# A change to a kernel

A Trainium2 kernel in Tile for eight cores. Each change is traced through the code before it is run; then its result is given, and at the end why.

## The inputs

From the reference program:

~~~python
kernel_name = 'mk_sandwich_d1_jaxref_r4_0dc602'
_drawn_inputs = setup_float32
def setup_float32(seed: int=0):
    np.random.seed(seed)
    _w = jnp.asarray
    def _L0_attn_setup():
        import jax, jax.numpy as jnp
        import numpy as np
        D_MODEL = 256
        NUM_HEADS = 16
        D_K = D_MODEL // NUM_HEADS
        B, S = (4, 512)
        key = jax.random.key(0)
        k1, k2, k3 = jax.random.split(key, 3)
        x = jax.random.normal(k1, (B, S, D_MODEL), dtype=jnp.float32)
        w_qkv = jax.random.normal(k2, (3, NUM_HEADS, D_K, D_MODEL), dtype=jnp.float32) / np.sqrt(D_MODEL)
        w_o = jax.random.normal(k3, (D_MODEL, D_MODEL), dtype=jnp.float32) / np.sqrt(D_MODEL)
        return {'x': x, 'w_qkv': w_qkv, 'w_o': w_o}
    _L0_attn_in = _L0_attn_setup()
    def _L0_ffn_setup():
        import jax, jax.numpy as jnp
        import numpy as np
        D_MODEL, D_FF, RANK = (256, 1024, 64)
        B, S = (4, 1024)
        key = jax.random.key(0)
        ks = jax.random.split(key, 7)
        return {'x': jax.random.normal(ks[0], (B, S, D_MODEL), dtype=jnp.float32), 'U1': jax.random.normal(ks[1], (D_MODEL, RANK), dtype=jnp.float32) * 0.02, 'V1': jax.random.normal(ks[2], (RANK, D_FF), dtype=jnp.float32) * 0.02, 'b1': jnp.zeros((D_FF,), dtype=jnp.float32), 'U2': jax.random.normal(ks[3], (D_FF, RANK), dtype=jnp.float32) * 0.02, 'V2': jax.random.normal(ks[4], (RANK, D_MODEL), dtype=jnp.float32) * 0.02, 'b2': jnp.zeros((D_MODEL,), dtype=jnp.float32)}
    _L0_ffn_in = _L0_ffn_setup()
    _d = {'L0_attn_x': _L0_attn_in['x'], 'L0_attn_w_qkv': _L0_attn_in['w_qkv'], 'L0_attn_w_o': _L0_attn_in['w_o'], 'L0_ffn_U1': _L0_ffn_in['U1'], 'L0_ffn_V1': _L0_ffn_in['V1'], 'L0_ffn_b1': _L0_ffn_in['b1'], 'L0_ffn_U2': _L0_ffn_in['U2'], 'L0_ffn_V2': _L0_ffn_in['V2'], 'L0_ffn_b2': _L0_ffn_in['b2']}
    _x0 = _d['L0_attn_x']
    _d['L0_attn_x'] = jax.random.normal(jax.random.fold_in(jax.random.key(0), 1), (8, 1024, 256), dtype=_x0.dtype)
    del _x0
    return _d
def setup_float32(seed=0):
    import zlib
    import numpy as np
    out = dict(_drawn_inputs(seed))
    spreads = {'L0_ffn_b1': (0.0, 0.1), 'L0_ffn_b2': (0.0, 0.1)}
    factors = {'L0_ffn_U1': 3.59, 'L0_ffn_V1': 3.605}
    for name, (base, spread) in spreads.items():
        noise = np.random.default_rng([zlib.crc32(name.encode()), seed]).standard_normal(out[name].shape)
        drawn = base * np.exp(spread * noise) if base else spread * noise
        out[name] = jnp.asarray(drawn.astype(out[name].dtype))
    for name, factor in factors.items():
        out[name] = (out[name] * factor).astype(out[name].dtype)
    return out
def setup_inputs():
    return {k: jnp.asarray(v).astype(jnp.bfloat16) for k, v in setup_float32(0).items()}
~~~

## The kernel

This version passes the check below.

~~~python
from concourse import mybir
import concourse.bass as bass
from concourse.masks import make_identity
FP = mybir.dt.float32
BF = mybir.dt.bfloat16
AF = mybir.ActivationFunctionType
ALU = mybir.AluOpType
EPS = 1e-5
NCH = 4
CW = 256
def input_shard_spec():
    return {"L0_attn_x": (("core_a", "core_b", "hbm"), None, None)}
def kernel(tc, ins, outs):
    nc = tc.nc
    out = outs[0]
    x_d = ins["L0_attn_x"][0].rearrange("(c t p) m -> c p t m", c=NCH, p=128)
    wqkv_d = ins["L0_attn_w_qkv"].rearrange("q h k m -> (q h k) m").rearrange("(r p) m -> p r m", p=128)
    with tc.sbuf_pool(name="const", bufs=1) as cp, \
         tc.sbuf_pool(name="work", bufs=2) as wp, \
         tc.sbuf_pool(name="ptp", bufs=8) as ptp, \
         tc.psum_pool(name="scp", bufs=3) as scp, \
         tc.psum_pool(name="avp", bufs=1) as avp, \
         tc.psum_pool(name="msp", bufs=1) as msp:
        xs = [cp.tile([128, 2, 256], BF, name=f"x{c}") for c in range(NCH)]
        wq_sb = cp.tile([128, 6, 256], BF, name="wq_sb")
        wo_sb = cp.tile([128, 2, 256], BF, name="wo_sb")
        u1 = cp.tile([128, 2, 64], BF, name="u1")
        v1 = cp.tile([65, 1024], BF, name="v1")
        u2 = cp.tile([128, 8, 64], BF, name="u2")
        v2 = cp.tile([65, 256], BF, name="v2")
        nc.sync.dma_start(out=xs[0][:], in_=x_d[0])
        nc.scalar.dma_start(out=wq_sb[:], in_=wqkv_d)
        for c in range(1, NCH):
            nc.sync.dma_start(out=xs[c][:], in_=x_d[c])
        nc.sync.dma_start(out=wo_sb[:], in_=ins["L0_attn_w_o"].rearrange("(r p) d -> p r d", p=128))
        nc.sync.dma_start(out=u1[:], in_=ins["L0_ffn_U1"].rearrange("(c p) r -> p c r", p=128))
        nc.sync.dma_start(out=v1[0:64, :], in_=ins["L0_ffn_V1"][:, :])
        nc.sync.dma_start(out=v1[64:65, :], in_=ins["L0_ffn_b1"][:].unsqueeze(0))
        nc.sync.dma_start(out=u2[:], in_=ins["L0_ffn_U2"].rearrange("(c p) r -> p c r", p=128))
        nc.sync.dma_start(out=v2[0:64, :], in_=ins["L0_ffn_V2"][:, :])
        nc.sync.dma_start(out=v2[64:65, :], in_=ins["L0_ffn_b2"][:].unsqueeze(0))
        warm = cp.tile([128, 512], BF, name="warm")
        nc.vector.memset(warm[:], 0.0)
        ident = cp.tile([128, 128], BF, name="ident")
        make_identity(nc, ident[:])
        nhalf = cp.tile([128, 2], FP, name="nhalf")
        nc.gpsimd.memset(nhalf[:], -0.5)
        wqk = cp.tile([128, 2, 4, 2, 4, 32], BF, name="wqk")
        nc.gpsimd.memset(wqk[:], 0.0)
        wv = cp.tile([128, 2, 256], BF, name="wv")
        woT = cp.tile([128, 2, 256], BF, name="woT")
        va = cp.tile([128, 8, 16, 17], BF, name="va")
        nc.gpsimd.memset(va[:], 1.0)
        xT = [cp.tile([128, 2, CW], BF, name=f"xT{c}") for c in range(NCH)]
        qT = [cp.tile([128, 4, CW], BF, name=f"qT{c}") for c in range(NCH)]
        kT = [cp.tile([128, 4, CW], BF, name=f"kT{c}") for c in range(NCH)]
        x1 = [cp.tile([128, 2, 256], FP, name=f"x1_{c}") for c in range(NCH)]
        nmr = [cp.tile([128, 2], FP, name=f"nmr{c}") for c in range(NCH)]
        res = [cp.tile([128, 2, 256], BF, name=f"res{c}") for c in range(NCH)]
        pT1 = [cp.tile([65, CW], BF, name=f"pT1_{c}") for c in range(NCH)]
        qf = [cp.tile([65, CW], BF, name=f"qf_{c}") for c in range(NCH)]
        for c in range(NCH):
            nc.gpsimd.memset(pT1[c][64:65, :], 1.0)
            nc.gpsimd.memset(qf[c][64:65, :], 1.0)
        every = [cp.tile([128, 8, 512], BF, name=f"ev{c}") for c in range(NCH)]
        def stats(src, tag):
            st = wp.tile([128, 2, 6], FP, name="st" + tag)
            mv = wp.tile([128, 2, 2], FP, name="mv" + tag)
            ve = wp.tile([128, 2], FP, name="ve" + tag)
            rs = wp.tile([128, 2], FP, name="rs" + tag)
            for t in range(2):
                nc.vector.bn_stats(st[:, t, :], src[t])
                nc.vector.bn_aggr(mv[:, t, :], st[:, t, :])
            nc.vector.tensor_scalar(ve[:], mv[:, :, 1], EPS, None, op0=ALU.add)
            nc.gpsimd.tensor_tensor(rs[:], ve[:], nhalf[:], op=ALU.pow)
            return mv, rs
        def ln_T(src, dst, tag):
            mv, rs = stats(src, tag)
            xn = wp.tile([128, 2, 256], BF, name="xn" + tag)
            for t in range(2):
                nc.vector.tensor_scalar(xn[:, t, :], src[t], mv[:, t, 0:1], rs[:, t:t + 1],
                                        op0=ALU.subtract, op1=ALU.mult)
            yield
            ps = msp.tile([128, 2, 256], BF, name="ms")
            for mc in range(2):
                for t in range(2):
                    nc.tensor.transpose(ps[:, mc, t * 128:(t + 1) * 128], xn[:, t, mc * 128:(mc + 1) * 128], ident[:])
            nc.vector.tensor_copy(dst[:], ps[:])
            yield
        def wtrans(r):
            ps = scp.tile([128, 2, 1024], BF, name="sc")[:, 0, 0:256].rearrange("p (c d) -> p c d", c=2)
            for mc in range(2):
                nc.tensor.transpose(ps[:, mc, :], wq_sb[:, r, mc * 128:(mc + 1) * 128], ident[:])
            if r < 4:
                qk, half = r // 2, r % 2
                dst = wqk[:, qk, half * 2:half * 2 + 2, :, :, 0:16].rearrange("p i c s d -> p (c s) i d")
                src = ps.rearrange("p c (s i d) -> p (c s) i d", i=2, d=16)
            else:
                dst = wv[:, :, (r - 4) * 128:(r - 3) * 128]
                src = ps
            if r % 2 == 0:
                nc.scalar.copy(dst, src)
            else:
                nc.vector.tensor_copy(dst, src)
        def prep(c):
            yield from ln_T([xs[c][:, t, :] for t in range(2)], xT[c], "a")
            n = 0
            for qk, dst in ((0, qT[c]), (1, kT[c])):
                big = scp.tile([128, 4, CW], FP, name="sc") if c == 0 else None
                for hp in range(2):
                    ps = big[:, hp * 2:hp * 2 + 2, :] if c == 0 else msp.tile([128, 2, CW], FP, name="ms")[:]
                    for t in range(2):
                        T = hp * 2 + t
                        for mc in range(2):
                            nc.tensor.matmul(ps[:, t, :], lhsT=wqk[:, qk, T, mc, :, :].rearrange("p s d -> p (s d)"),
                                             rhs=xT[c][:, mc, :], start=(mc == 0), stop=(mc == 1))
                    if c == 0 and hp == 0:
                        nc.scalar.copy(dst[:, hp * 2:hp * 2 + 2, :], ps)
                    else:
                        nc.vector.tensor_copy(dst[:, hp * 2:hp * 2 + 2, :], ps)
                    yield
            ps = msp.tile([128, 2, 256], FP, name="ms")
            for t in range(2):
                for mc in range(2):
                    nc.tensor.matmul(ps[:, t, :], lhsT=xT[c][:, mc, t * 128:(t + 1) * 128], rhs=wv[:, mc, :],
                                     start=(mc == 0), stop=(mc == 1))
            nc.vector.tensor_copy(va[:, 2 * c:2 * c + 2, :, 0:16], ps[:].rearrange("p t (h d) -> p t h d", d=16))
            yield
        def wo_prep():
            for r in range(2):
                ps = msp.tile([128, 2, 128], BF, name="ms")
                for dc in range(2):
                    nc.tensor.transpose(ps[:, dc, :], wo_sb[:, r, dc * 128:(dc + 1) * 128], ident[:])
                nc.vector.tensor_copy(woT[:, :, r * 128:(r + 1) * 128], ps[:])
                yield
        units = []
        for c in range(NCH):
            for g in range(4):
                for kb in range(2 * c + 2):
                    units.append((c, g, kb))
        st_sc, st_pt, st_av = {}, {}, {}
        def S(n):
            c, g, kb = units[n]
            gp, gl = g // 2, g % 2
            w0 = 128 if kb == 2 * c + 1 else 0
            sc = scp.tile([128, 2, 2, CW], FP, name="sc")
            st_sc[n] = sc
            for i in range(2):
                for b in range(2):
                    j, T = 2 * gl + b, 2 * gp + i
                    nc.tensor.matmul(sc[:, b, i, w0:], lhsT=kT[kb // 2][32 * j:32 * j + 32, T, (kb % 2) * 128:(kb % 2) * 128 + 128],
                                     rhs=qT[c][32 * j:32 * j + 32, T, w0:], start=True, stop=True)
        def E(n):
            c, g, kb = units[n]
            w0 = 128 if kb == 2 * c + 1 else 0
            sc = st_sc.pop(n)
            pt = ptp.tile([128, 4, CW], BF, name="pt")
            st_pt[n] = pt
            nc.scalar.activation(pt[:, :, w0:], sc[:].rearrange("p b i q -> p (b i) q")[:, :, w0:], AF.Exp, scale=0.25)
            if kb >= 2 * c:
                nc.gpsimd.affine_select(out=pt[:, :, w0:w0 + 128], in_=pt[:, :, w0:w0 + 128], pattern=[[0, 4], [1, 128]],
                                        base=0, channel_multiplier=-1, compare_op=ALU.is_ge, fill=0.0)
        def A(n):
            c, g, kb = units[n]
            gp, gl = g // 2, g % 2
            pt = st_pt.pop(n)
            if (c, gp) not in st_av:
                st_av[c, gp] = avp.tile([128, 2, 8, 17], FP, name="av")
            av = st_av[c, gp]
            last = kb == 2 * c + 1
            for t in range(1 if last else 0, 2):
                for j in range(4):
                    nc.tensor.matmul(av[:, t, gl * 4 + j, :], lhsT=pt[:, j, t * 128:(t + 1) * 128], rhs=va[:, kb, g * 4 + j, :],
                                     start=(gl == 0 and kb == 0 and t == 0 and j == 0), stop=last,
                                     skip_group_check=True)
            if gl == 1 and last:
                if gp == 0:
                    st_at[c] = wp.tile([128, 2, 256], BF, name="at")
                rc = wp.tile([128, 2, 8], FP, name="rc")
                nc.vector.reciprocal(rc[:], av[:, :, :, 16])
                nc.vector.tensor_tensor(st_at[c][:, :, gp * 128:(gp + 1) * 128].rearrange("p t (h d) -> p t h d", d=16), av[:, :, :, 0:16],
                                        rc[:].unsqueeze(3).to_broadcast([128, 2, 8, 16]), op=ALU.mult)
                if gp == 1:
                    bg.append(post(c))
        st_at = {}
        def post(c):
            at = st_at[c]
            yield
            yield
            aT = wp.tile([128, 2, CW], BF, name="aT")
            ps = msp.tile([128, 2, CW], BF, name="ms")
            for dc in range(2):
                for t in range(2):
                    nc.tensor.transpose(ps[:, dc, t * 128:(t + 1) * 128], at[:, t, dc * 128:(dc + 1) * 128], ident[:])
            nc.vector.tensor_copy(aT[:], ps[:])
            yield
            po = msp.tile([128, 2, 256], FP, name="ms")
            for t in range(2):
                for dc in range(2):
                    nc.tensor.matmul(po[:, t, :], lhsT=aT[:, dc, t * 128:(t + 1) * 128], rhs=woT[:, dc, :],
                                     start=(dc == 0), stop=(dc == 1))
            mv, rs = stats([po[:, t, :] for t in range(2)], "b")
            for t in range(2):
                nc.vector.scalar_tensor_tensor(x1[c][:, t, :], po[:, t, :], rs[:, t:t + 1], xs[c][:, t, :], op0=ALU.mult, op1=ALU.add)
            nc.vector.scalar_tensor_tensor(nmr[c][:], mv[:, :, 0], -1.0, rs[:], op0=ALU.mult, op1=ALU.mult)
            yield
            yield
            yield
            yield
            hT = wp.tile([128, 2, CW], BF, name="hT")
            for _ in ln_T([x1[c][:, t, :] for t in range(2)], hT, "c"):
                yield
                yield
            pp = msp.tile([64, CW], FP, name="ms")
            for mc in range(2):
                nc.tensor.matmul(pp[:], lhsT=u1[:, mc, :], rhs=hT[:, mc, :], start=(mc == 0), stop=(mc == 1))
            nc.vector.tensor_copy(pT1[c][0:64, :], pp[:])
            yield
        gst = {}
        def ffn_h(c, hf):
            if hf == 0:
                gst[c] = wp.tile([128, 8, CW], BF, name="gs")
            ph = scp.tile([128, 4, CW], FP, name="sc")
            for f in range(4):
                ff = hf * 4 + f
                nc.tensor.matmul(ph[:, f, :], lhsT=v1[:, ff * 128:(ff + 1) * 128], rhs=pT1[c][:], start=True, stop=True)
            nc.scalar.activation(gst[c][:, hf * 4:hf * 4 + 4, :], ph[:], AF.Gelu_apprx_tanh)
        def ffn_o(c):
            gs = gst[c]
            pq = msp.tile([64, CW], FP, name="ms")
            for f in range(8):
                nc.tensor.matmul(pq[:], lhsT=u2[:, f, :], rhs=gs[:, f, :], start=(f == 0), stop=(f == 7))
            nc.vector.tensor_copy(qf[c][0:64, :], pq[:])
            yield
            pf = msp.tile([128, 2, 256], FP, name="ms")
            for t in range(2):
                nc.tensor.matmul(pf[:, t, :], lhsT=qf[c][:, t * 128:(t + 1) * 128], rhs=v2[:], start=True, stop=True)
            mv, rs = stats([pf[:, t, :] for t in range(2)], "d")
            cst = wp.tile([128, 2], FP, name="cst")
            nc.vector.tensor_tensor(cst[:], mv[:, :, 0], rs[:], op=ALU.mult)
            nc.vector.tensor_tensor(cst[:], nmr[c][:], cst[:], op=ALU.subtract)
            ft = wp.tile([128, 2, 256], FP, name="ft")
            for t in range(2):
                nc.vector.scalar_tensor_tensor(ft[:, t, :], pf[:, t, :], rs[:, t:t + 1], x1[c][:, t, :], op0=ALU.mult, op1=ALU.add)
                nc.vector.tensor_scalar(res[c][:, t, :], ft[:, t, :], cst[:, t:t + 1], None, op0=ALU.add)
            yield
        bg = []
        def step():
            if bg:
                gen = bg.pop(0)
                try:
                    next(gen)
                    bg.append(gen)
                except StopIteration:
                    step()
        prep_gen = {c: prep(c) for c in range(1, NCH)}
        def finish(gen):
            for _ in gen:
                pass
        with tc.manual_schedule(engines={mybir.EngineType.PE, mybir.EngineType.Activation}):
            wps = msp.tile([128, 512], FP, name="ms")
            for _ in range(8):
                nc.tensor.matmul(wps[:], lhsT=warm[:, 0:128], rhs=warm[:], start=True, stop=True)
            for r in range(6):
                wtrans(r)
            finish(prep(0))
            bg.append(prep_gen[1])
            step()
            bg.append(wo_prep())
            N = len(units)
            S(0)
            S(1)
            started = 1
            for n in range(0, N, 2):
                for m in (n + 2, n + 3):
                    if m < N:
                        if units[m][0] != units[m - 1][0]:
                            finish(prep_gen[units[m][0]])
                        S(m)
                E(n)
                E(n + 1)
                if n >= 1:
                    A(n - 1)
                A(n)
                c = units[n][0]
                if c + 1 > started and c + 1 < NCH:
                    started = c + 1
                    bg.insert(0, prep_gen[c + 1])
                step()
                step()
            A(N - 1)
            tasks = [(cc_, hf) for cc_ in range(NCH - 1) for hf in range(2)]
            for k in range(len(tasks)):
                step()
                step()
                ffn_h(*tasks[k])
                if tasks[k][1] == 1:
                    bg.append(ffn_o(tasks[k][0]))
            while bg:
                step()
            for hf in range(2):
                ffn_h(NCH - 1, hf)
            finish(ffn_o(NCH - 1))
        with tc.collective(replica_groups=[list(range(8))], shared_outs=[e[:] for e in every], sems=4) as cc:
            for c in range(NCH):
                cc.remote_dma_broadcast_einops(every[c][:], res[c][:].rearrange("p t m -> p (t m)"), remote_sem=cc.sems[c], repeat="R p f -> S p R f")
            for c in range(NCH):
                cc.wait_inc(cc.sems[c], 16, acquire=[every[c][:]])
        od = out.rearrange("r (c t p) m -> c p r t m", c=NCH, p=128)
        for c in range(NCH):
            ev = every[c][:].rearrange("p r (t m) -> p r t m", t=2)
            for t in range(2):
                eng = nc.sync if t == 0 else nc.scalar
                eng.dma_start(out=od[c][:, :, t, :], in_=ev[:, :, t, :])
~~~

## The check

Each version is built for the chip and then run in the instruction-level simulator with its race detector on. The run must end, and the outputs must be finite and agree with the reference within bounds. A version can fail by a data race, a semaphore race, a deadlock, NaN or inf, wrong values, a read of memory that it has not written, or a refusal by the build. The simulator fills memory that was never written with NaN and refuses most reads of bytes that still belong to an earlier tile. Tile gives a tile its slot at its first write; tiles of one tag take their slots in the order in which the code first writes them, while other ready work may be reordered; a deadlock over slots is found when the kernel is built.

## Change 1, to the kernel above

~~~diff
--- before.py
+++ after.py
@@ -76,6 +76,7 @@
             return mv, rs
         def ln_T(src, dst, tag):
             mv, rs = stats(src, tag)
+            yield
             xn = wp.tile([128, 2, 256], BF, name="xn" + tag)
             for t in range(2):
                 nc.vector.tensor_scalar(xn[:, t, :], src[t], mv[:, t, 0:1], rs[:, t:t + 1],
@@ -200,17 +201,13 @@
                     nc.tensor.matmul(po[:, t, :], lhsT=aT[:, dc, t * 128:(t + 1) * 128], rhs=woT[:, dc, :],
                                      start=(dc == 0), stop=(dc == 1))
             mv, rs = stats([po[:, t, :] for t in range(2)], "b")
+            yield "hold"
             for t in range(2):
                 nc.vector.scalar_tensor_tensor(x1[c][:, t, :], po[:, t, :], rs[:, t:t + 1], xs[c][:, t, :], op0=ALU.mult, op1=ALU.add)
             nc.vector.scalar_tensor_tensor(nmr[c][:], mv[:, :, 0], -1.0, rs[:], op0=ALU.mult, op1=ALU.mult)
             yield
-            yield
-            yield
-            yield
             hT = wp.tile([128, 2, CW], BF, name="hT")
-            for _ in ln_T([x1[c][:, t, :] for t in range(2)], hT, "c"):
-                yield
-                yield
+            yield from ln_T([x1[c][:, t, :] for t in range(2)], hT, "c")
             pp = msp.tile([64, CW], FP, name="ms")
             for mc in range(2):
                 nc.tensor.matmul(pp[:], lhsT=u1[:, mc, :], rhs=hT[:, mc, :], start=(mc == 0), stop=(mc == 1))
@@ -236,6 +233,7 @@
             for t in range(2):
                 nc.tensor.matmul(pf[:, t, :], lhsT=qf[c][:, t * 128:(t + 1) * 128], rhs=v2[:], start=True, stop=True)
             mv, rs = stats([pf[:, t, :] for t in range(2)], "d")
+            yield "hold"
             cst = wp.tile([128, 2], FP, name="cst")
             nc.vector.tensor_tensor(cst[:], mv[:, :, 0], rs[:], op=ALU.mult)
             nc.vector.tensor_tensor(cst[:], nmr[c][:], cst[:], op=ALU.subtract)
@@ -245,19 +243,32 @@
                 nc.vector.tensor_scalar(res[c][:, t, :], ft[:, t, :], cst[:, t:t + 1], None, op0=ALU.add)
             yield
         bg = []
+        held = []
+        def advance(gen):
+            try:
+                r = next(gen)
+            except StopIteration:
+                return False
+            if r == "hold":
+                held.append(gen)
+            return True
         def step():
-            if bg:
+            if held:
+                advance(held.pop())
+                return
+            while bg:
                 gen = bg.pop(0)
-                try:
-                    next(gen)
+                if advance(gen):
                     bg.append(gen)
-                except StopIteration:
-                    step()
+                    return
         prep_gen = {c: prep(c) for c in range(1, NCH)}
         def finish(gen):
-            for _ in gen:
-                pass
-        with tc.manual_schedule(engines={mybir.EngineType.PE, mybir.EngineType.Activation}):
+            while held:
+                advance(held.pop())
+            while advance(gen):
+                while held:
+                    advance(held.pop())
+        with tc.manual_schedule(engines={mybir.EngineType.PE, mybir.EngineType.Activation, mybir.EngineType.DVE}):
             wps = msp.tile([128, 512], FP, name="ms")
             for _ in range(8):
                 nc.tensor.matmul(wps[:], lhsT=warm[:, 0:128], rhs=warm[:], start=True, stop=True)
@@ -265,6 +276,7 @@
                 wtrans(r)
             finish(prep(0))
             bg.append(prep_gen[1])
+            step()
             step()
             bg.append(wo_prep())
             N = len(units)
@@ -279,15 +291,16 @@
                         S(m)
                 E(n)
                 E(n + 1)
-                if n >= 1:
+                if n >= 2:
+                    A(n - 2)
                     A(n - 1)
-                A(n)
                 c = units[n][0]
                 if c + 1 > started and c + 1 < NCH:
                     started = c + 1
                     bg.insert(0, prep_gen[c + 1])
                 step()
                 step()
+            A(N - 2)
             A(N - 1)
             tasks = [(cc_, hf) for cc_ in range(NCH - 1) for hf in range(2)]
             for k in range(len(tasks)):
~~~

### Trace

1. The diff in order.
   - `ln_T` gains a `yield` between `stats` and the allocation of `xn`.
   - `post` gains `yield "hold"` after `stats` on `po` (tag `ms`, one buffer), loses three bare yields, and takes `ln_T` by `yield from`.
   - `ffn_o` gains `yield "hold"` after `stats` on `pf` (also tag `ms`).
   - `held` and `advance` are new; `step` and `finish` are rewritten around them.
   - `manual_schedule` now includes DVE.
   - One more `step()` runs before `bg.append(wo_prep())`.
   - The loop emits `A(n - 2)`, `A(n - 1)` in place of `A(n - 1)`, `A(n)`; `A(N - 2)` is added after it.

2. The `yield` in `ln_T` leaves `mv`, `rs` and the source live across a pause. Tags are `sta`/`mva`/`rsa` for prep and `stc`/`mvc`/`rsc` for post, two buffers each. prep(2) is inserted at n=8, after `finish(prep_gen[1])` at n=6 (m=8). prep(3) is inserted at n=24, after prep(2) finished at n=22. So one user of tag "a" exists at a time. For post, the sources are `x1[c]`, which has one tile per chunk in a bufs=1 pool. No reuse can reach a live tile here.

3. Can another `ms` tile be first written while `po` or `pf` is still to be read? That would stop PE on a slot whose release sits behind it in program order. When `advance` sees "hold" it does `held.append(gen)`. The next `step` begins with `if held: advance(held.pop()); return`, so `po` is read by the `scalar_tensor_tensor` pair before any other generator moves. If the hold falls on the second `step()` of an iteration, the code in between is `S` (tag `sc`), `finish`, `E` (tag `pt`) and `A` (tag `av`). `finish` drains `held` before its first `advance(gen)`. In the tail the code in between is `ffn_h`, which uses `sc` and `gs`. For `finish(ffn_o(3))` the inner `while held` resumes the same generator. No `ms` tile is allocated inside a hold.

4. A held generator is in `held` and also in `bg`, because `advance` returns True and `step` appends it. Can it run twice or get lost? While `held` is non-empty, `step` does not touch `bg`, and a pop removes it from `held`. If it ends while held, the later `bg.pop(0)` meets StopIteration, `advance` returns False, and the `while bg` loop takes the next one. `while bg: step()` cannot stop early, since a held generator keeps `bg` non-empty.

5. The `A` loop, with units 8+16+24+32 = 80. At n=0 no A is emitted. n=2 gives A(0), A(1); n=40 gives A(38), A(39); n=78 gives A(76), A(77). The lines after the loop give A(78) and A(79). Every unit occurs once and in the same order, so the lone `start` per `av` tile still comes first. As the Trainium skill's PSUM page puts it, a `first_mm` clears bits over the bank and later matmuls overwrite where clear. The one start per (c, gp) keeps its place ahead of that tile's others.

6. The `pt` count: E(n) and E(n+1) are emitted before A(n-2), so tiles n-2 to n+1 are live, four of eight buffers. The `sc` count: S(n+2) and S(n+3) precede E(n), so four tiles contend for three buffers and S(n+3) waits for E(n). E(n) needs S(n), earlier on PE; a `pt` slot freed by A(n-8), emitted at iteration n-6; and earlier ACT work. None of these lies behind S(n+3), so this forward edge closes no cycle.

7. Does DVE in program order make a cycle? DVE instructions wait for PE results written earlier in the code, for the GpSimd `pow` written earlier, and for slots. Slots whose releasing reader comes later in the code are the danger.
   - `av`: the reciprocal and the multiply are emitted inside the closing `A`, before the next `av` is written.
   - `at` (two buffers): at(2) is first written in A(35), at n=36. post(0) joins at n=8 with A(7) and makes its transposes on its third advance, long before. at(3) is written in A(63), at n=64; post(1) joins at n=24 with A(23).
   - `hT`, `aT`, `ft`, `cst`: each is read within a few advances of its own generator; `rc` is read inside the closing `A`. With 9 advances per `post` and 28 or more steps between the joins of successive posts up to post(3), three tiles cannot overlap.
   
   The only later-release edge remains that of step 6, and ACT alone serves it.

8. Is any consumer now emitted before its producer? woT: after the two initial steps of prep(1), the loop steps give wo_prep r=0 at n=0 and r=1 at n=2; post(0) joins only at n=8. kT, qT and va of chunk c: `finish` precedes the first S at m=8, 24 and 48, and the As come later still. pT1: post(0) and post(1) end inside the loop. post(2) joins at n=48 and gets up to 32 steps against the 9 it needs, with prep(3) already finished at n=46. ffn_h(0..2) thus come after the writes.

9. The tail by hand. k=0: post(3) advances 1 and 2. k=1: advance 3 (aT), advance 4 (hold), then `ffn_h(0,1)`, and ffn_o(0) joins. k=2: the held advance 5 writes `x1[3]`, advance 6 does stats. k=3: ffn_o(0) runs its `u2` matmuls, post(3) advance 7. k=4: ffn_o(0) holds, then is resumed. So gs(0) is read in the code before gs(2) is first written in `ffn_h(2,0)` at k=4. `while bg` then completes post(3) and the rest before `ffn_h(3, hf)`, so `pT1[3]` and `x1[3]` are written. `nmr[3]` comes in advance 5, before ffn_o(3) reads it.

10. Operands: no instruction is new or changed in shape; the GpSimd pow still reads SBUF only. The collective reads `res[c]`, and all four are written by ffn_o before it. On DVE and GpSimd, two SBUF tensor operands still start at partition 0.

11. The riskiest new access is the read of `po`/`pf` after the hold, with the single `ms` buffer and DVE in order. It is closed by `if held:` at the top of `step` and by the drain at the top of `finish`. The second risk, DVE blocking on a slot, is closed by the counts of step 7. The values computed are the same in the same accumulation order. The forecast is that the version passes; what remains is how the builder treats DVE under the manual order.

Verdict before the run: it passes the check (chance of passing: 88 in 100).

### Result

The version passed the check.

## Why change 1 passed

A near version deadlocked:

~~~text
concourse.bass_interp.DeadlockException: Deadlock detected!
Tile ms_645 (needed by I-646, InstMatmult from kernel.py::116) is waiting for a slot of tag 'ms' (without tag= or offset=, a tile's tag is its name) of pool 'msp' (bufs=1); all of that tag's slots are held by ms_600.
If the tiles on a line above must be live at the same time, raise bufs= for their tag or give some of them another tag.
Core 0, ins I-647, InstMatmult from kernel.py::116 deadlocked waiting for instruction I-646, InstMatmult from kernel.py::116 to start in instruction I-647
[cut]
~~~

From that version to this one:

~~~diff
--- before.py
+++ after.py
@@ -202,5 +202,5 @@
                                      start=(dc == 0), stop=(dc == 1))
             mv, rs = stats([po[:, t, :] for t in range(2)], "b")
-            yield
+            yield "hold"
             for t in range(2):
                 nc.vector.scalar_tensor_tensor(x1[c][:, t, :], po[:, t, :], rs[:, t:t + 1], xs[c][:, t, :], op0=ALU.mult, op1=ALU.add)
@@ -234,5 +234,5 @@
                 nc.tensor.matmul(pf[:, t, :], lhsT=qf[c][:, t * 128:(t + 1) * 128], rhs=v2[:], start=True, stop=True)
             mv, rs = stats([pf[:, t, :] for t in range(2)], "d")
-            yield
+            yield "hold"
             cst = wp.tile([128, 2], FP, name="cst")
             nc.vector.tensor_tensor(cst[:], mv[:, :, 0], rs[:], op=ALU.mult)
@@ -244,16 +244,29 @@
             yield
         bg = []
+        held = []
+        def advance(gen):
+            try:
+                r = next(gen)
+            except StopIteration:
+                return False
+            if r == "hold":
+                held.append(gen)
+            return True
         def step():
-            if bg:
+            if held:
+                advance(held.pop())
+                return
+            while bg:
                 gen = bg.pop(0)
-                try:
-                    next(gen)
+                if advance(gen):
                     bg.append(gen)
-                except StopIteration:
-                    step()
+                    return
         prep_gen = {c: prep(c) for c in range(1, NCH)}
         def finish(gen):
-            for _ in gen:
-                pass
+            while held:
+                advance(held.pop())
+            while advance(gen):
+                while held:
+                    advance(held.pop())
         with tc.manual_schedule(engines={mybir.EngineType.PE, mybir.EngineType.Activation, mybir.EngineType.DVE}):
             wps = msp.tile([128, 512], FP, name="ms")
~~~

The version holds because no other `ms` tile is first written between the matmuls into `po` or `pf` and the last DVE read of that tile. The `ms` tag has one buffer, and DVE now keeps code order. `yield "hold"` makes `advance` put the generator in `held`. The opening test of `step`, `if held: advance(held.pop()); return`, and the draining loop in `finish` then resume it before any other generator.

In the near version the same places had a bare `yield`, and `step` rotated to another generator. The message says ms_645, needed by a matmul at kernel.py::116, waits for the slot held by ms_600, and that I-647 waits for I-646. Counting lines, that matmul is the `wqk` one in `prep`. The message does not name the pair, but following the steps by hand gives it: `post(0)` writes its `po` at n=14, and the first step at n=16 lets prep(2) write its next `ms` tile before `post(0)` resumes. The copy of the new tile then precedes the `scalar_tensor_tensor` reads of `po` in DVE order: the copy waits for the matmul, the matmul for the slot, and the slot for reads behind the copy.

That the tag has one slot and that ms_600 holds it comes from the message; that a slot is released only after its tile's readers is Tile's rule, which the message does not state; the order comes from `manual_schedule`. In the original kernel these reads followed `stats` with no yield between, and DVE was not in the manual set. The same fault at `pf` alone is not run.

On a chip. No chip run of this version is shown, and a pass in the simulator leaves that open.

The trace in hindsight. The forecast was right. Step 3 decided it: it asked whether another `ms` tile could be written during a hold and closed this with `held` in `step` and `finish`.

Step 7 is false in "28 or more steps between the joins of successive posts up to post(3)". The joins are at n=8, 24, 48 and after the loop, so the gaps are 16, 24 and 32 steps, the first two shared with `prep`. Its conclusion survives, since 40 steps separate post(0) from post(2).

The doubt in step 11 about DVE under the manual order is settled for the build and the simulator by the pass.

To carry over. When a yield is put between the writes and the last reads of a single-buffer tile, and the reading engine is placed in code order, check that no other generator can write that tag before the reader resumes.
